# A change to a kernel

A Trainium2 kernel in raw Bass. Each change is traced through the code before it is run; then its result is given, and at the end why.

## The inputs

From the reference program:

~~~python
kernel_name = 'mk_xattn_seq_d4_seqx_r4_b56f73'
~~~

The reference program's inputs, by name, type and shape:

~~~text
x: float32 [4, 512, 512]
ctx_2048: float32 [4, 1601, 512]
mask_BxS2_bf1: bool [4, 1601]
mask_Bx1xSxS2_ff0: float32 [4, 1, 512, 1601]
mask_BxS2_ik0: int32 [4, 1601]
L0_xattn_ln1_w: float32 [512]
L0_xattn_ln1_b: float32 [512]
L0_xattn_ln2_w: float32 [512]
L0_xattn_ln2_b: float32 [512]
L0_xattn_maa_x: float32 [512]
L0_xattn_maa_w1: float32 [512, 160]
L0_xattn_maa_w2: float32 [5, 32, 512]
L0_xattn_maa_stack: float32 [5, 512]
L0_xattn_time_decay: float32 [512]
L0_xattn_decay_w1: float32 [512, 64]
L0_xattn_decay_w2: float32 [64, 512]
L0_xattn_faaaa: float32 [32, 16]
L0_xattn_Wr: float32 [512, 512]
L0_xattn_Wk: float32 [512, 512]
L0_xattn_Wv: float32 [512, 512]
L0_xattn_Wg: float32 [512, 512]
L0_xattn_Wo: float32 [512, 512]
L0_xattn_gn_w: float32 [512]
L0_xattn_gn_b: float32 [512]
L0_xattn_ffn_maa_k: float32 [512]
L0_xattn_ffn_maa_r: float32 [512]
L0_xattn_ffn_Wk: float32 [512, 512]
L0_xattn_ffn_Wr: float32 [512, 512]
L0_xattn_ffn_Wv: float32 [512, 512]
L1_xattn_Wq: float32 [512, 512]
L1_xattn_Wk: float32 [512, 512]
L1_xattn_Wv: float32 [512, 512]
L1_xattn_Wo: float32 [512, 512]
L1_xattn_ln_gamma: float32 [512]
L1_xattn_ln_beta: float32 [512]
L1_xattn_gate: float32 [1]
L2_xattn_Wq: float32 [512, 512]
L2_xattn_bq: float32 [512]
L2_xattn_Wk: float32 [512, 128]
L2_xattn_bk: float32 [128]
L2_xattn_Wv: float32 [512, 128]
L2_xattn_bv: float32 [128]
L2_xattn_Wo: float32 [512, 512]
L2_xattn_bo: float32 [512]
L2_xattn_gamma: float32 [512]
L2_xattn_beta: float32 [512]
L3_xattn_q_w: float32 [512, 512]
L3_xattn_q_b: float32 [512]
L3_xattn_kv_w: float32 [512, 1024]
L3_xattn_kv_b: float32 [1024]
L3_xattn_out_w: float32 [512, 512]
L3_xattn_out_b: float32 [512]
L3_xattn_postnorm_w: float32 [512]
L3_xattn_mlp_w1: float32 [512, 2048]
L3_xattn_mlp_b1: float32 [2048]
L3_xattn_mlp_w2: float32 [2048, 512]
L3_xattn_mlp_b2: float32 [512]
~~~

## The kernel

This version passes the check below. Parts that the changes do not touch are left out, as marked.

~~~python
from contextlib import ExitStack
import concourse.bass as bass
from concourse import mybir
F32, F16 = mybir.dt.float32, mybir.dt.float16
U8, I32 = mybir.dt.uint8, mybir.dt.int32
ALU, ACT, AX = mybir.AluOpType, mybir.ActivationFunctionType, mybir.AxisListType
P = 128
B, T, E = 4, 512, 512
C = E // P
S2 = 1601
KT = 512
FULL, TAIL = S2 // KT, S2 % KT
HS = 16
# ... lines 14 to 18 left out
    def sb(self, name, shape, dt=F32):
        return self.ctx.enter_context(self.nc.sbuf_tensor(f"{self.tag}_{name}", shape, dt))
    def ps(self, name, shape, dt=F32):
        return self.ctx.enter_context(self.nc.psum_tensor(f"{self.tag}_{name}", shape, dt))
    def sem(self, name):
        s = self.ctx.enter_context(self.nc.semaphore(f"{self.tag}_{name}"))
        self.sems.append(s)
        return s
# ... lines 27 to 36 left out
        self.eng, self.sem, self.n = eng, sem, 0
# ... lines 38 to 43 left out
        self.nc, self.pe, self.psum, self.product, self.drained, self.j = nc, pe, psum, product, drained, 0
# ... lines 45 to 55 left out
        self.nc, self.act, self.psum, self.product, self.drained, self.j = nc, act, psum, product, drained, 0
# ... lines 57 to 62 left out
def load_weights(sp, sem, pairs):
    for dst, src in pairs:
        sp.dma_start(dst, src).then_inc(sem, 16)
# ... lines 66 to 70 left out
def setup(nc, ctx, w):
    ph = Phase(nc, ctx, "const")
# ... lines 73 to 78 left out
    k["head"] = ph.sb("head", [P, P])
    k["headmean"] = ph.sb("headmean", [P, P])
    loaded, made, step, stored = ph.sem("loaded"), ph.sem("made"), ph.sem("step"), ph.sem("stored")
    with ExitStack() as short:
# ... lines 83 to 90 left out
        def _(sp):
            sp.dma_start(m8[:], w["mask1"]).then_inc(loaded, 16)
            sp.dma_start(m32[:], w["mask3"]).then_inc(loaded, 16)
            sp.dma_start(k["ident"][:], w["c_ident"]).then_inc(loaded, 16)
            sp.dma_start(k["head"][:], w["c_head"]).then_inc(loaded, 16)
# ... lines 96 to 101 left out
        def _(dve):
# ... lines 103 to 107 left out
            dve.wait_ge(loaded, 16 * 4)
            link(nc.vector.tensor_scalar(k["headmean"][:], k["head"][:], 1.0 / HS, None, ALU.mult))
            for m, row in ((m8, row1), (m32, row3)):
                link(nc.vector.tensor_copy(keep[:], m[:]))
                link(nc.vector.tensor_scalar(keep[:], keep[:], 0.0, MASKED, ALU.not_equal, ALU.mult))
                link(nc.vector.tensor_scalar(row[:], keep[:], MASKED, None, ALU.subtract))
# ... lines 114 to 116 left out
def rwkv_inputs(nc, w, k):
    with ExitStack() as ctx:
        ph = Phase(nc, ctx, "mix")
# ... lines 120 to 127 left out
        prev = ph.sb("prev", [P, B, C])
        x, dx, y = ([ph.sb(f"{n}{i}", [P, C, T]) for i in range(2)] for n in ("x", "dx", "y"))
        xn = [ph.sb(f"xn{i}", [P, C, T + 1]) for i in range(2)]
        u, sq = ph.sb("u", [P, C, T]), ph.sb("sq", [P, C, T])
# ... lines 132 to 142 stand in the diff
            ph.sem(n) for n in ("centred", "squared", "totalled", "shifted", "mixed", "decayed", "reduced", "marked", "made", "flagged"))
        ORDER = (1, 0, 2, 3, 4)
        OUTS = {"key": (0, "s_k", "Wk"), "decay2": (1, "s_w", None), "value": (2, "s_v", "Wv"), "recept": (3, "s_r", "Wr"),
                "gate": (4, "s_g", "Wg")}
        PLANES = B * C
        def order():
# ... lines 149 to 153 left out
            for b in range(B):
# ... lines 155 to 160 left out
                yield b, "value", range(C)
# ... lines 162 to 164 left out
                yield b, "recept", range(C)
                if more:
                    yield b + 1, "lora", range(2)
                yield b, "gate", range(0, 2)
                if more:
                    yield b + 1, "mix10", range(2 * C)
                yield b, "gate", range(2, C)
# ... lines 172 to 174 left out
        ends, total = {}, 0
        for b, what, part in order():
            total += len(part)
            ends[b, what] = total
        def out_index(b, what):
            return 5 * b + list(OUTS).index(what)
        with nc.Block() as block:
            @block.sync
            def _(sp):
# ... lines 184 to 191 left out
                def load_weight(sem, dst, src):
                    sp.dma_start(dst, src).then_inc(wloaded[sem], 16)
                load_x(0)
                for dst, src in ((lnw, "ln1_w"), (lnb, "ln1_b"), (mx, "maa_x"), (td, "time_decay"), (stack, "maa_stack")):
                    sp.dma_start(dst[:], w[src]).then_inc(small, 16)
# ... lines 197 to 209 left out
                for b in range(B):
                    for what in OUTS:
                        sp.wait_ge(drained, ends[b, what])
                        if what == "decay2":
# ... lines 214 to 219 stand in the diff
                                planes += 1
                        if what == "recept" and b + 2 < B:
                            load_x(b + 2)
                sp.wait_ge(made, 1)
# ... lines 224 to 229 stand in the diff
                group = Banks(nc, pe, psum, product, drained)
                def mix_two(i, j):
                    for c in range(C):
                        f = slice(c * P, (c + 1) * P)
                        if group.j >= 7:
                            pe.wait_ge(drained, group.j - 6)
                        for n in (i, j):
                            r = slice(32 * n, 32 * n + 32)
                            nc.tensor.matmul(psum[:, group.j % 8, :], w2[r, f], th[r, :], start=True, stop=True,
                                             tile_position=(32 * n, 0)).then_inc(product, 1)
# ... lines 240 to 283 left out
            def _(act):
                drain = Drains(nc, act, psum, product, drained)
                act.wait_ge(small, 16 * 6)
                for b, what, part in order():
# ... lines 288 to 302 left out
                    elif what in ("mix10", "mix23"):
                        pair = (1, 0) if what == "mix10" else (2, 3)
                        if b:
                            act.wait_ge(product, max(ends[b - 1, n] for n in (("decay1", "key") if what == "mix10" else ("value", "recept"))))
# ... lines 307 to 309 left out
                    elif what == "mix4":
                        if b:
                            act.wait_ge(product, ends[b - 1, "gate"])
                        for c in part:
                            drain(lerp[4][:, c, :], ACT.Identity, bias=stack[:, 4, c:c + 1])
                    elif what == "decay1":
                        drain(dh_[:], ACT.Tanh, m=64)
                    elif what == "masks":
                        drain(count[:], ACT.Identity, n=2 * PLANES)
                    else:
# ... lines 320 to 325 stand in the diff
                                drain(dst[:, o, :], ACT.Exp, bias=td[:, o:o + 1])
                            act.wait_ge(drained, ends[b, "decay2"])
                            nc.scalar.activation(dst[:], dst[:], ACT.Exp, scale=-1.0).then_inc(decayed, 1)
# ... lines 329 to 334 stand in the diff
                dve.wait_ge(small, 16 * 6)
                planes = 0
                def total_chunks(of):
                    link(nc.vector.tensor_tensor(sq[:, 0:2, :], of[:, 0:2, :], of[:, 2:C, :], ALU.add))
                    nc.vector.tensor_tensor(sq[:, 0, :], sq[:, 0, :], sq[:, 1, :], ALU.add).then_inc(totalled, 1)
# ... lines 340 to 342 left out
                for b, what, part in order():
                    xb, xnb, dxb = x[b % 2], xn[b % 2], dx[b % 2]
                    if what == "mean":
# ... lines 346 to 348 left out
                        nc.vector.tensor_tensor(xb[:], xb[:], bc(mean[:], C), ALU.subtract).then_inc(centred, 1)
                    elif what == "std":
# ... lines 351 to 359 left out
                                                         ALU.mult, ALU.add))
                        link(nc.vector.tensor_tensor(dxb[:], xnb[:, :, 0:T], xnb[:, :, 1:], ALU.subtract))
                        if b:
                            dve.wait_ge(product, ends[b - 1, "lora"])
                        for c in range(C):
# ... lines 365 to 370 stand in the diff
                            interpolate(b, i)
                    if what == "mix4" or b and what in ("mean", "mix23"):
                        more = PLANES if (b, what) == (B - 1, "mix4") else planes + (2 if what == "mix4" else 1)
                        for j in range(planes, more):
# ... lines 375 to 402 left out
def norm_steps(nc, dve, link, x, mean, centred_x, std, gamma, beta, out, drained, centred, mean_at, std_at, done, n=T):
    dve.wait_ge(drained, mean_at)
    nc.vector.tensor_tensor(centred_x[:, :, 0:n], x[:, :, 0:n], bc(mean[:, 0:n], C), ALU.subtract).then_inc(centred, 1)
# ... lines 406 to 412 left out
def split_store(sp, sem, w, name, b, rows, hi, lo, cols=slice(0, T)):
    n = cols.stop - cols.start if isinstance(cols, slice) else T
    for part, half in (("hi", hi), ("lo", lo)):
        dst = w[name + part].rearrange("(b c p) t -> b p c t", b=B, p=P)[b]
        sp.dma_start(dst[:, :, cols], half[:, :, 0:n]).then_inc(sem, 16)
def rwkv_outputs(nc, w, k):
    with ExitStack() as ctx:
        ph = Phase(nc, ctx, "ffn")
# ... lines 421 to 424 left out
        gate, g, sq, o, dx, mk, mr, kk, rr, oq = (big(n) for n in ("gate", "g", "sq", "o", "dx", "mk", "mr", "kk", "rr", "oq"))
# ... lines 426 to 430 left out
        small, rows, product, drained, step = (ph.sem(n) for n in ("small", "rows", "product", "drained", "step"))
# ... lines 432 to 466 left out
        ends, count = {}, 0
        for b, what, part in order():
            count += len(part)
            ends[b, what] = count
        with nc.Block() as block:
            @block.sync
            def _(sp):
# ... lines 474 to 477 left out
                def load_gate(b):
                    if b:
                        sp.wait_ge(gated, b)
                    sp.dma_start(gate[:], w["s_g"][b].rearrange("c p t -> p c t")).then_inc(gloaded, 16)
# ... lines 482 to 517 left out
            def _(pe):
# ... lines 519 to 533 left out
                def head_spread(b):
# ... lines 535 to 537 left out
                    for c in range(C):
                        nc.tensor.matmul(psum[:, group.j % 8, :], headrow[32 * c:32 * c + 32, :], gstd[32 * c:32 * c + 32, :],
                                         start=True, stop=True, tile_position=(32 * c, 0)).then_inc(product, 1)
# ... lines 541 to 574 left out
            def _(act):
# ... lines 576 to 581 left out
                for b, what, part in order():
# ... lines 583 to 610 left out
                    elif what == "key":
                        if b:
                            act.wait_ge(product, ends[b - 1, "value"])
# ... lines 614 to 637 left out
            def _(dve):
# ... lines 639 to 647 left out
                for b, what, part in order():
# ... lines 649 to 652 left out
                    if what == "gmean":
                        nc.vector.tensor_tensor(a[:], a[:], g[:], ALU.subtract).then_inc(gcentred, 1)
# ... lines 655 to 657 left out
                    elif what == "gspread":
# ... lines 659 to 664 left out
                        nc.vector.tensor_tensor(a[:], a[:], gate[:], ALU.mult).then_inc(gated, 1)
# ... lines 666 to 670 left out
                    elif what == "mean":
                        nc.vector.tensor_tensor(o[:], xb[:], bc(mean[:], C), ALU.subtract).then_inc(centred, 1)
                        dve.wait_ge(squared, b + 1)
                        total_chunks(sq)
                    elif what == "std":
# ... lines 676 to 685 left out
                        if b:
                            dve.wait_ge(product, ends[b - 1, "gate"])
# ... lines 688 to 696 left out
                    else:
# ... lines 698 to 700 left out
                        nc.vector.tensor_tensor(qlo[:], oq[:], qhi[:], ALU.subtract).then_inc(halved, 1)
# ... lines 702 to 705 left out
        self.hi, self.lo = hi, lo
# ... lines 707 to 717 left out
        self.first = PRELUDE + self.b * LOOP + self.i * LONG
# ... lines 719 to 742 left out
    if what in ("mean", "std"):
# ... lines 744 to 747 left out
def scan_and_keys(nc, w, k):
    with ExitStack() as ctx:
        ph = Phase(nc, ctx, "scan")
        STEPS, AFTER = B * C * HS, 8
        SR, ZR, VR, CR, PB = 4, 8, 4, 3, 5
# ... lines 753 to 755 left out
        ends, when, cost, count = {}, {}, {}, 0
        for t, what, m in group_order(tiles):
# ... lines 758 to 762 left out
        for t, what, m in group_order(tiles):
            host = tiles[max(0, t.t - 1) if what == "mean" else t.t]
            when[t.t, what, m] = host.first + int(host.steps * spent.get(host.t, 0.0) / cost[host.t])
            spent[host.t] = spent.get(host.t, 0.0) + group_cost(t, what)
        when[0, "mean", 0] = 7
        def end(t, what, m=None):
            return ends[t, what, {"k": C - 1, "v": len(tiles[t].width) - 1}[what[0]] if m is None and what != "k2" else m or 0]
# ... lines 770 to 776 stand in the diff
        S = [ph.sb(f"states{i}", [P, T + 1]) for i in range(SR)]
        Z = [ph.sb(f"z{i}", [P, T]) for i in range(ZR)]
        ruk, bv = ph.sb("ruk", [P, T]), ph.sb("bv", [P, T])
        o = [ph.sb(f"o{i}", [P, T]) for i in range(2)]
        W = {n: Halves(ph.sb(n + "h", [P, C, m], F16), ph.sb(n + "l", [P, C, m], F16))
             for n, m in (("Wk2", P), ("Wv2", P), ("k_w3", E), ("v_w3", E), ("Wk1", E), ("Wv1", E))}
        x = [ph.sb(f"x{i}", [P, C, KT]) for i in range(2)]
        xs = Halves(ph.sb("xh", [P, C, KT], F16), ph.sb("xl", [P, C, KT], F16))
        as_ = Halves(ph.sb("ah", [P, C, KT], F16), ph.sb("al", [P, C, KT], F16))
        xc, kf = ph.sb("xc", [P, C, KT]), ph.sb("kf", [P, C, KT])
        hi, lo = ([ph.sb(f"{n}{i}", [P, C, KT], F16) for i in range(2)] for n in ("hi", "lo"))
        k2f, k2hi, k2lo = ph.sb("k2f", [P, 1, KT]), ph.sb("k2hi", [P, 1, KT], F16), ph.sb("k2lo", [P, 1, KT], F16)
# ... lines 789 to 795 left out
        rows = {"bv2": Halves(ph.sb("bv2h", [1, P], F16), ph.sb("bv2l", [1, P], F16))}
        one = ph.sb("one", [1, P], F16)
        vb = ph.ps("vb", [P, VR, T])
        acc = ph.ps("acc", [P, T])
        psum = ph.ps("psum", [P, CR, KT])
        first, ready = ph.sem("first"), ph.sem("ready")
        loaded = [ph.sem(f"loaded{i}") for i in range(2)]
        spread, mul, scanned, seeded, zdone, reduced, rukdone, outdone = (
            ph.sem(n) for n in ("spread", "mul", "scanned", "seeded", "zdone", "reduced", "rukdone", "outdone"))
        stored = [ph.sem(f"stored{i}") for i in range(2)]
        product, drained, copied = ph.sem("product"), ph.sem("drained"), ph.sem("copied")
# ... lines 807 to 812 left out
        vstored = [ph.sem(f"valstored{i}") for i in range(4)]
# ... lines 814 to 817 left out
        def item(q, i):
            return q * ITEMS + i + (1 if i > PB else 0)
        def lane(i):
            return 4 * (i % 4) + i // 4
        with nc.Block() as block:
            @block.sync
            def _(sp):
                def load(q):
                    if q >= 2:
                        sp.wait_ge(outdone, q - 1)
# ... lines 828 to 833 stand in the diff
                def stage(j):
                    if j == 5:
                        sp.wait_ge(wlow, 3)
                    sp.dma_start(stages[j][1], chunked(w[stages[j][0]])).then_inc(staged[j], 16)
                def load_x(t):
# ... lines 839 to 843 left out
                def keys_out(t, nth, name, hi_, lo_):
                    sp.wait_ge(halves, 3 * t.t + nth)
                    for part, half in (("hi", hi_), ("lo", lo_)):
                        dst = rows_of(w[name + part], t.b)
                        sp.dma_start(dst[:, :, t.t0:t.t0 + t.n], half[:, :, 0:t.n]).then_inc(kstored[name], 16)
                def value_out(t, name, m, buf, sem):
                    sp.wait_ge(drained, end(t.t, name, m))
                    d = HS if name == "v2" else P
                    dst = w[name].rearrange("(b g) s d -> b s g d", b=B)[t.b, t.t0 + m * P:t.t0 + m * P + t.width[m]]
                    sp.dma_start(dst, buf[m][0:t.width[m]].rearrange("p (g d) -> p g d", d=d)).then_inc(sem, 16)
                def keys():
# ... lines 855 to 860 left out
                    for t in tiles:
# ... lines 862 to 869 left out
                        for m in range(len(t.width)):
                            yield when[t.t, "v3", m] + 2
                            value_out(t, "v3", m, v, vstored[m])
                        keys_out(t, 2, "k3", hi[0], lo[0])
                        for m in range(len(t.width)):
                            yield when[t.t, "v1", m] + 2
# ... lines 876 to 882 stand in the diff
                    sp.dma_start(vec[n][:], w[n]).then_inc(first, 16)
                for n in row:
                    sp.dma_start(row[n][:], w[n].unsqueeze(0)).then_inc(first, 16)
                for j in range(3):
# ... lines 887 to 903 left out
                for m in range(4):
                    of = sum(1 for t in tiles if m < len(t.width))
                    sp.wait_ge(v2stored[m], 16 * of)
                    sp.wait_ge(vstored[m], 32 * of)
            @block.tensor
# ... lines 909 to 922 stand in the diff
                    pe.wait_ge(mul, m + 1 - VR)
                    nc.tensor.matmul(vb[:, m % VR, :], head[:].rearrange("p d h -> p (d h)"), ruk[:], start=True, stop=True).then_inc(spread, 1)
                def reduce_four(g):
                    q, j = g // 4, g % 4
# ... lines 927 to 929 left out
                    for r in range(4):
                        ins = nc.tensor.matmul(acc[32 * r:32 * r + 32, :], red[:, j, :], Z[(4 * g + r) % ZR][:],
                                               start=j == 0, stop=j == 3, tile_position=(0, 32 * r))
                    ins.then_inc(reduced, 1)
                made = 0
                def group(pairs, m=P, n=KT):
# ... lines 936 to 938 left out
                    for i, (left, right) in enumerate(pairs):
# ... lines 940 to 944 left out
                def value_group(t, weight, half, m, bias=None, n=E):
                    wd = t.width[m]
                    pairs = split_pairs([(half[:, c, m * P:m * P + wd], W[weight][:, c, :]) for c in range(C)])
                    if bias is not None:
                        pairs += [(one[0:1, 0:wd], bias.hi[:]), (one[0:1, 0:wd], bias.lo[:])]
# ... lines 950 to 979 left out
                pe.wait_ge(first, 16 * 8)
# ... lines 981 to 995 left out
            def _(act):
                def seed(n):
# ... lines 998 to 1000 left out
                    nc.scalar.activation(S[n % SR][:, 0:1], s0[:, q, lane(i):lane(i) + 1], ACT.Identity).then_inc(seeded, 1)
                at = 0
                def drain(out, func, m=P, n=KT, also=None, **kw):
                    nonlocal at
                    act.wait_ge(product, at + 1)
                    if also is not None:
                        nc.scalar.activation(also, psum[0:m, at % CR, 0:n], func, **kw).then_inc(copied, 1)
                    nc.scalar.activation(out, psum[0:m, at % CR, 0:n], func, **kw).then_inc(drained, 1)
                    at += 1
                def weight_high(j):
                    name, stage = stages[j]
                    act.wait_ge(staged[j], 16)
                    nc.scalar.activation(W[name].hi[:], stage, ACT.Identity, scale=WSCALE).then_inc(whigh, 1)
# ... lines 1014 to 1021 left out
                def x_high(t):
# ... lines 1023 to 1025 left out
                    nc.scalar.activation(xs.hi[:, :, 0:t.n], x[t.t % 2][:, :, 0:t.n], ACT.Identity).then_inc(xhigh, 1)
# ... lines 1027 to 1044 left out
                def keys():
# ... lines 1046 to 1056 left out
                    for t in tiles:
# ... lines 1058 to 1074 left out
                        for o in range(C):
# ... lines 1076 to 1079 left out
                            drain(hi[0][:, o, 0:n], ACT.Identity, n=n, also=kf[:, o, 0:n], scale=1.0 / WSCALE, bias=vec["k_b3"][:, o:o + 1])
# ... lines 1081 to 1083 left out
                        for m, wd in enumerate(t.width):
                            yield when[t.t, "v3", m] + 1
                            if t.t:
                                act.wait_ge(vstored[m], 32 * sum(1 for s in tiles[:t.t] if m < len(s.width)))
# ... lines 1088 to 1097 left out
                        for o in range(C):
                            yield when[t.t, "k1", o] + 1
                            drain(hi[1][:, o, 0:n], ACT.Identity, n=n, also=kf[:, o, 0:n], scale=1.0 / WSCALE)
                            if o == 2 and after:
                                square(after)
                        for m, wd in enumerate(t.width):
                            yield when[t.t, "v1", m] + 1
                            act.wait_ge(vstored[m], 32 * sum(1 for s in tiles[:t.t] if m < len(s.width)) + 16)
                            drain(v[m][0:wd], ACT.Identity, m=wd, n=E, scale=1.0 / WSCALE)
                act.wait_ge(first, 16 * 8)
# ... lines 1108 to 1117 left out
            def _(pool):
                def weigh_state(n):
# ... lines 1120 to 1123 left out
                    nc.gpsimd.tensor_tensor(Z[n % ZR][:], src["r"][n // HS % 2][:], S[n % SR][:, 0:T], ALU.mult).then_inc(zdone, 1)
# ... lines 1125 to 1164 left out
            def _(dve):
                for j in range(4):
# ... lines 1167 to 1169 left out
                    nc.vector.tensor_copy(red[:, j, 8 * j:8 * j + 8], k["head"][:, 0:P:HS]).then_inc(ready, 1)
                dve.wait_ge(ready, 5)
                nc.vector.tensor_copy(head[:], k["head"][:, 0:P:HS].unsqueeze(1).broadcast_to([P, HS, 8])).then_inc(ready, 1)
                nc.vector.memset(one[:], 1.0).then_inc(ready, 1)
                dve.wait_ge(first, 16 * 8)
                for n in row:
                    nc.vector.tensor_scalar(rows[n].hi[:], row[n][:], WSCALE, None, ALU.mult).then_inc(ready, 1)
                dve.wait_ge(ready, 8)
                for n in row:
                    nc.vector.scalar_tensor_tensor(rows[n].lo[:], row[n][:], WSCALE, rows[n].hi[:], ALU.mult, ALU.subtract).then_inc(ready, 1)
# ... lines 1180 to 1186 stand in the diff
                    nc.vector.tensor_tensor(A[n % 2][:], src["k"][q % 2][:], vb[:, item(q, i) % VR, :], ALU.mult).then_inc(mul, 1)
                def scan(n):
                    q, i = divmod(n, HS)
                    dve.wait_ge(mul, item(q, i) + 1)
                    if n >= SR:
                        dve.wait_ge(zdone, n - SR + 1)
                    nc.vector.tensor_tensor_scan(S[n % SR][:, 1:], src["w"][q % 2][:], A[n % 2][:], s0[:, q, lane(i):lane(i) + 1],
                                                 ALU.mult, ALU.add).then_inc(scanned, 1)
                def weigh(q):
                    nc.vector.scalar_tensor_tensor(ruk[:], src["r"][q % 2][:], bonus[:, q % C:q % C + 1], src["k"][q % 2][:],
                                                   ALU.mult, ALU.mult).then_inc(rukdone, 1)
                def bonus_values(q):
                    m = q * ITEMS + PB + 1
                    dve.wait_ge(spread, m + 1)
                    if q:
                        dve.wait_ge(outdone, q)
                    nc.vector.tensor_tensor(bv[:], src["v"][q % 2][:], vb[:, m % VR, :], ALU.mult).then_inc(mul, 1)
# ... lines 1204 to 1208 left out
                def weight_low(j):
                    name, stage = stages[j]
                    dve.wait_ge(whigh, j + 1)
                    nc.vector.scalar_tensor_tensor(W[name].lo[:], stage, WSCALE, W[name].hi[:], ALU.mult, ALU.subtract).then_inc(wlow, 1)
                def centre(t):
# ... lines 1214 to 1219 left out
                    nc.vector.tensor_tensor(xc[:, :, 0:n], x[t.t % 2][:, :, 0:n], bc(mean[:, 0:n], C), ALU.subtract).then_inc(centred, 1)
                def x_low(t):
                    n = t.n
                    dve.wait_ge(xhigh, t.t + 1)
                    nc.vector.tensor_tensor(xs.lo[:, :, 0:n], x[t.t % 2][:, :, 0:n], xs.hi[:, :, 0:n], ALU.subtract).then_inc(xsplit, 1)
# ... lines 1225 to 1230 left out
                def a_low(t):
                    n = t.n
                    dve.wait_ge(scaled, 2 * C * (t.t + 1))
                    nc.vector.tensor_tensor(as_.lo[:, :, 0:n], xc[:, :, 0:n], as_.hi[:, :, 0:n], ALU.subtract).then_inc(asplit, 1)
                def key_low(t, name, full, hi_, lo_):
# ... lines 1236 to 1239 left out
                    nc.vector.tensor_tensor(lo_[:, :, 0:n], full[:, :, 0:n], hi_[:, :, 0:n], ALU.subtract).then_inc(halves, 1)
# ... lines 1241 to 1286 left out
def attention(nc, w, k, layer, add=False):
# ... lines 1288 to 1304 left out
    NB = 3
# ... lines 1306 to 1309 left out
    with ExitStack() as ctx:
        ph = Phase(nc, ctx, f"att{layer}{'m' if add else ''}")
# ... lines 1312 to 1317 left out
        part = ph.sb("part", [P, QUAD * C, PIECES])
# ... lines 1319 to 1321 left out
        recip, spread, out = ph.sb("recip", [P, T]), ph.sb("spread", [P, T]), ph.sb("out", [P, T])
# ... lines 1323 to 1332 left out
        fixed, loaded = ph.sem("fixed"), [ph.sem(f"loaded{i}") for i in range(NB)]
# ... lines 1334 to 1361 left out
        def load(sp, j, i):
            def go(dst, src):
                sp.dma_start(dst, src).then_inc(loaded[i], 16)
# ... lines 1365 to 1381 left out
        def run(j, steps, left=None):
# ... lines 1383 to 1389 left out
            with nc.Block() as block:
                @block.sync
                def _(sp):
# ... lines 1393 to 1424 left out
                    for i in range(NB):
                        if loads(i, len(plan)):
                            sp.wait_ge(loaded[i], 16 * LOADS * loads(i, len(plan)))
                @block.tensor
                def _(pe):
                    seen1 = 0
                    for s, (p2, p1, _) in enumerate(plan):
                        def pass1():
                            i = p1[1]
                            if loads(i, s):
                                pe.wait_ge(loaded[i], 16 * LOADS * loads(i, s))
# ... lines 1436 to 1451 left out
                        if p2:
# ... lines 1453 to 1464 left out
                            def mix(t):
# ... lines 1466 to 1470 left out
                                for h in range(QUAD):
                                    v0 = 0 if KH == 1 else 32 * h
                                    ins = nc.tensor.matmul(sums[32 * h:32 * h + 32, 0, :], V[i][0:kw, t, v0:v0 + 32],
                                                           pr[0:kw, h, :], start=t == 0, stop=t == NT - 1,
                                                           tile_position=(0, 32 * h))
                                ins.then_inc(mixdone, 1)
                            def denominators(of):
# ... lines 1478 to 1481 left out
                                for h in range(QUAD):
                                    ins = nc.tensor.matmul(sums[32 * h:32 * h + 32, 1, :], k["ones"][:, 0:32],
                                                           acc[of % 2][:, h, :], start=True, stop=True,
                                                           tile_position=(0, 32 * h))
# ... lines 1486 to 1507 left out
                def _(act):
                    for s, (p2, p1, _) in enumerate(plan):
# ... lines 1510 to 1515 left out
                        for kt in range(NT if p2 else 0):
# ... lines 1517 to 1524 left out
                            for h in range(QUAD):
                                n = g * QUAD + h
                                act.wait_ge(masked if add else shifted, n + 1)
                                src = summed if add else scores2
# ... lines 1529 to 1551 left out
                def _(dve):
# ... lines 1553 to 1578 left out
                    for s, (p2, p1, _) in enumerate(plan):
                        def pass1():
                            for u in range(UNITS):
# ... lines 1582 to 1585 left out
                                dst, src = part[:, h * C + c, piece:piece + 1], scores1[:, n % RING1, 0:k1 - k0]
# ... lines 1587 to 1662 left out
def cross_attention(nc, w, k, layer):
# ... lines 1664 to 1697 left out
    with ExitStack() as ctx:
        ph = Phase(nc, ctx, f"att{layer}")
# ... lines 1700 to 1704 left out
        part = [ph.sb(f"part{i}", [P, QUAD * C, PIECES]) for i in range(2)]
# ... lines 1706 to 1712 left out
        spread = ph.sb("spread", [P, T])
# ... lines 1714 to 1720 left out
        loaded = [ph.sem(f"loaded{i}") for i in range(NB)]
# ... lines 1722 to 1727 left out
        gathered, summed, inverted, parked, broadcast, weighed, normed = (
            ph.sem(n) for n in ("gathered", "summed", "inverted", "parked", "broadcast", "weighed", "normed"))
# ... lines 1730 to 1733 left out
        with nc.Block() as block:
# ... lines 1735 to 1814 left out
            def _(pe):
# ... lines 1816 to 1852 left out
                def mix(s, kt):
# ... lines 1854 to 1859 left out
                    for h in range(QUAD):
                        ins = nc.tensor.matmul(sums[32 * h:32 * h + 32, :], V[s % 2][0:kw(kt), kt, 32 * h:32 * h + 32],
                                               prob[g % NP][0:kw(kt), h, :], start=kt == 0, stop=kt == NT - 1,
                                               tile_position=(0, 32 * h))
# ... lines 1864 to 2032 left out
def queries_and_grouped(nc, w, k):
# ... lines 2034 to 2039 left out
    SIDES, EACH = 2, QUAD // 2
# ... lines 2041 to 2057 left out
    ends = {}
    for e, (what, b) in enumerate(order()):
        ends[what, b] = (e + 1) * C
# ... lines 2061 to 2068 left out
    with ExitStack() as ctx:
        ph = Phase(nc, ctx, "att2")
# ... lines 2071 to 2074 left out
        part = [ph.sb(f"part{i}", [P, SIDES, EACH * C, PIECES]) for i in range(2)]
# ... lines 2076 to 2080 left out
        spread = ph.sb("spread", [P, T])
        out = [ph.sb(f"out{i}", [P, T]) for i in range(2)]
        W = {n: ph.sb(n, [P, C, E]) for n in ("Wo1", "Wq2")}
        bq, gate = ph.sb("bq", [P, C]), ph.sb("gate", [P, 1])
# ... lines 2085 to 2091 left out
        product, drained, step = ph.sem("product"), ph.sem("drained"), ph.sem("step")
# ... lines 2093 to 2095 left out
        loaded = [ph.sem(f"loaded{i}") for i in range(NB)]
# ... lines 2097 to 2100 left out
        gathered, inverted, parked, broadcast, normed = (
            ph.sem(n) for n in ("gathered", "inverted", "parked", "broadcast", "normed"))
# ... lines 2103 to 2105 left out
        with nc.Block() as block:
            @block.sync
            def _(sp):
# ... lines 2109 to 2123 left out
                def load_queries(s):
                    i, q0 = s % NB, s * QUAD * dh
                    sp.wait_ge(qstored, 32 * (s // 8 + 1))
                    for a in range(SIDES):
                        for n, (qp, kp) in enumerate(HALF):
                            r = slice(64 * a + n * dh, 64 * a + (n + 1) * dh)
                            src = w[f"q2{qp}"][q0:q0 + QUAD * dh].rearrange("(e a d) t -> a d e t", e=EACH, a=SIDES)
# ... lines 2131 to 2213 left out
            def _(pe):
                freed, taken = {}, 0
                def take(what, sem, value):
# ... lines 2217 to 2221 left out
                    freed[b] = (sem, value)
# ... lines 2223 to 2228 left out
                def pass1():
                    due = 0
                    for p in range(N * UNITS):
                        q, u = divmod(p, UNITS)
                        i = q % NB
                        if u == 0:
                            pe.wait_ge(loaded[i], 16 * LOADS * (q // NB + 1))
# ... lines 2236 to 2319 left out
            def _(act):
# ... lines 2321 to 2333 left out
                nc.scalar.activation(gate[:], gate[:], ACT.Tanh).then_inc(step, 1)
# ... lines 2335 to 2337 left out
                for what, b in order():
# ... lines 2339 to 2344 left out
                    for c in range(C):
                        act.wait_ge(product, j + 1)
                        if what == "out":
                            nc.scalar.activation(y[:, c, :], lower[:, j % (RING2 + 1), :], ACT.Identity, scale=gate[:]).then_inc(drained, 1)
# ... lines 2349 to 2373 left out
            def _(pool):
                def normalise(s):
# ... lines 2376 to 2380 left out
                    nc.gpsimd.tensor_tensor(out[i][:], sums_sb[i][:], spread[:], ALU.mult).then_inc(normed, 1)
# ... lines 2382 to 2384 left out
            def _(dve):
# ... lines 2386 to 2402 left out
                def finish_mid(what, b):
# ... lines 2404 to 2407 left out
                    else:
# ... lines 2409 to 2411 left out
                        nc.vector.tensor_tensor(qlo[:], query[:], qhi[:], ALU.subtract).then_inc(halved, 1)
# ... lines 2413 to 2419 left out
                for g in range(G):
                    s, kt = divmod(g, NT)
# ... lines 2422 to 2435 left out
        attention(nc, w, k, 2, add=True)
def scratch(nc, w):
    def dram(name, shape, dt=F32):
        w[name] = nc.dram_tensor(name, shape, dt).ap()
# ... lines 2440 to 2445 stand in the diff
        dram(n, [B, E, T])
    for n in ("o1", "o2", "o3"):
        dram(n, [B * E, T])
    for j in (1, 2, 3):
        for part in ("hi", "lo"):
            dram(f"q{j}{part}", [B * E, T], F16)
    for j, rows in ((1, E), (2, P), (3, E)):
        for part in ("hi", "lo"):
            dram(f"k{j}{part}", [B * rows, S2], F16)
    for part in ("hi", "lo"):
        dram(f"kx{part}", [B * E, T], F16)
    dram("v1", [B * QUAD, S2, P])
    dram("v2", [B * 8, S2, HS])
    dram("v3", [B * QUAD, S2, P])
    dram("vx", [B * QUAD, T, P])
    dram("tops", [QUAD * C, P], F16)
    dram("anymask", [1, 1], I32)
    dram("tops_f32", [QUAD * C, P])
    dram("recips", [2, QUAD, T])
def between_1_2(nc, w, k):
    with ExitStack() as ctx:
        ph = Phase(nc, ctx, "mid1")
        W = {n: ph.sb(n, [P, C, E]) for n in ("Wo1", "Wq2")}
        bq, gate = ph.sb("bq", [P, C]), ph.sb("gate", [P, 1])
        o, x = ([ph.sb(f"{n}{b}", [P, C, T]) for b in range(B)] for n in ("o", "x"))
        y, q = ph.sb("y", [P, C, T]), ph.sb("q", [P, C, T])
        qhi, qlo = ph.sb("qhi", [P, C, T], F16), ph.sb("qlo", [P, C, T], F16)
        psum = ph.ps("psum", [P, 8, T])
        small, wloaded = ph.sem("small"), [ph.sem(f"wloaded{i}") for i in range(2)]
        product, drained, step = ph.sem("product"), ph.sem("drained"), ph.sem("step")
# ... lines 2476 to 2484 left out
        ends, count = {}, 0
        for what, b in order():
            count += C
            ends[what, b] = count
        with nc.Block() as block:
            @block.sync
            def _(sp):
# ... lines 2492 to 2503 left out
                sp.dma_start(gate[:], w["gate1"].unsqueeze(0).broadcast_to([P, 1])).then_inc(small, 16)
# ... lines 2505 to 2531 left out
            def _(act):
                drain = Drains(nc, act, psum, product, drained)
                act.wait_ge(small, 32)
                nc.scalar.activation(gate[:], gate[:], ACT.Tanh).then_inc(step, 1)
                nc.scalar.activation(bq[:], bq[:], ACT.Identity, scale=HS ** -0.5).then_inc(step, 1)
                act.wait_ge(step, 2)
                for what, b in order():
                    if what == "out":
                        if b:
                            act.wait_ge(added, b)
                        for c in range(C):
                            drain(y[:, c, :], ACT.Identity, scale=gate[:])
# ... lines 2544 to 2552 left out
            def _(dve):
                for what, b in order():
# ... lines 2555 to 2558 left out
                    else:
# ... lines 2560 to 2562 left out
                        nc.vector.tensor_tensor(qlo[:], q[:], qhi[:], ALU.subtract).then_inc(halved, 1)
        ph.renew()
def latents_and_attention(nc, w, k):
# ... lines 2566 to 2608 left out
    ends, count = {}, 0
    for what, b, *part in order():
        count += 1 if what in ("mean", "std") else len(part[0]) if part else C
        ends[what, b] = count
# ... lines 2613 to 2620 left out
    with ExitStack() as ctx:
        ph = Phase(nc, ctx, f"att{layer}")
        Q = [ph.sb(f"q{i}", [P, QUAD, T], F16) for i in range(NB)]
        K = [ph.sb(f"k{i}", [P, QUAD, NK], F16) for i in range(2)]
        part = [ph.sb(f"part{i}", [P, QUAD * C, PIECES]) for i in range(2)]
# ... lines 2626 to 2628 left out
        with ExitStack() as first:
# ... lines 2630 to 2634 left out
            hi, lo = ([mid.sb(f"{n}{i}", [P, C, T], F16) for i in range(2)] for n in ("hi", "lo"))
# ... lines 2636 to 2646 left out
        spread = ph.sb("spread", [P, T])
# ... lines 2648 to 2652 left out
        small, product, drained, step = ph.sem("small"), ph.sem("product"), ph.sem("drained"), ph.sem("step")
# ... lines 2654 to 2658 left out
        qstored, kstored, vstored = ph.sem("qstored"), ph.sem("kstored"), ph.sem("valstored")
        fixed, cleared = ph.sem("fixed"), ph.sem("cleared")
        loaded = [ph.sem(f"loaded{i}") for i in range(NB)]
# ... lines 2662 to 2667 left out
        gathered, summed, inverted, parked, broadcast, weighed, normed = (
            ph.sem(n) for n in ("gathered", "summed", "inverted", "parked", "broadcast", "weighed", "normed"))
# ... lines 2670 to 2673 left out
        with nc.Block() as block:
            @block.sync
            def _(sp):
# ... lines 2677 to 2687 left out
                def store_values(b):
                    sp.wait_ge(drained, ends["value", b])
                    for i in range(C):
                        dst = w["vx"].rearrange("(b g) s d -> b s g d", b=B)[b, i * P:(i + 1) * P]
                        sp.dma_start(dst, v[:, i, :].rearrange("p (g d) -> p g d", g=QUAD)).then_inc(vstored, 16)
                def start_weights(n):
                    sp.dma_start(W[n][:], chunked(w[n])).then_inc(wloaded[n], 16)
                def load_keys(s):
# ... lines 2696 to 2699 left out
                    for n, (qp, kp) in enumerate(HALF):
                        r = slice(n * dh, (n + 1) * dh)
                        sp.dma_start(Q[i][r], w[f"q{layer}{qp}"][rows].rearrange("(h d) t -> d h t", d=dh)).then_inc(loaded[i], 16)
                        sp.dma_start(K[i][r, :, latents:],
                                     w[f"k{layer}{kp}"][rows].rearrange("(h d) t -> d h t", d=dh)).then_inc(loaded[i], 16)
# ... lines 2705 to 2806 left out
            def _(pe):
# ... lines 2808 to 2846 left out
                def mix(s, kt):
# ... lines 2848 to 2853 left out
                    for h in range(QUAD):
                        ins = nc.tensor.matmul(sums[32 * h:32 * h + 32, :], V[s % 2][0:kw(kt), kt, 32 * h:32 * h + 32],
                                               prob[g % NP][0:kw(kt), h, :], start=kt == 0, stop=kt == NT - 1,
                                               tile_position=(0, 32 * h))
# ... lines 2858 to 3071 left out
            def _(dve):
# ... lines 3073 to 3096 left out
                def finish_dense(what, b):
# ... lines 3098 to 3107 left out
                    elif what == "std":
# ... lines 3109 to 3111 left out
                        if b >= 2:
                            dve.wait_ge(xstored[b % 2], 16 * (b // 2))
                            dve.wait_ge(product, ends["value", b - 2])
# ... lines 3115 to 3117 left out
                    else:
# ... lines 3119 to 3122 left out
                        nc.vector.tensor_tensor(lo[nth][:], qk[:], hi[nth][:], ALU.subtract).then_inc(halved, 1)
# ... lines 3124 to 3140 left out
                dve.wait_ge(vstored, 16 * C * B)
# ... lines 3142 to 3155 left out
def final(nc, w, k, out):
    with ExitStack() as ctx:
        ph = Phase(nc, ctx, "mlp")
# ... lines 3159 to 3166 left out
        small, product, drained, step = ph.sem("small"), ph.sem("product"), ph.sem("drained"), ph.sem("step")
        wloaded = {n: ph.sem(f"{n}_loaded") for n in ("wo", "w1", "w2")}
        oloaded, xloaded = ([ph.sem(f"{n}loaded{i}") for i in range(2)] for n in ("o", "x"))
# ... lines 3170 to 3182 left out
        ends, count = {}, 0
        for b, what, part in order():
# ... lines 3185 to 3318 left out
def layout(inputs):
# ... lines 3320 to 3340 left out
    for n in ("ln1_w", "ln1_b", "ln2_w", "ln2_b", "maa_x", "maa_w1", "maa_stack", "time_decay", "decay_w1",
              "decay_w2", "gn_w", "gn_b", "ffn_maa_k", "ffn_maa_r"):
        o[n] = np.ascontiguousarray(L0[n])
    for n in ("Wq", "Wk", "Wv", "Wo"):
        o[n + "1"] = tr(L1[n])
    for n in ("ln_gamma", "ln_beta", "gate"):
        o[n + "1"] = np.ascontiguousarray(L1[n])
    for n, a in L2.items():
        o[n + "2"] = np.ascontiguousarray(a)
    kv, kvb = L3.pop("kv_w"), L3.pop("kv_b")
    for j, n in enumerate("kv"):
        o[n + "_w3"] = np.ascontiguousarray(kv.reshape(E, E, 2)[..., j])
        o[n + "_b3"] = np.ascontiguousarray(kvb.reshape(E, 2)[..., j])
    for n, a in L3.items():
        o[n + "3"] = np.ascontiguousarray(a)
    o["mask1"] = np.ascontiguousarray(g["mask_BxS2_bf1"]).view(np.uint8)
    o["mask3"] = np.ascontiguousarray(g["mask_BxS2_ik0"])
    am = g["mask_Bx1xSxS2_ff0"][:, 0]
    o["mask2"] = np.ascontiguousarray(am)
    o["mask2_t"] = tr(am)
    i = np.arange(P)
    head, pos = i // HS, i % HS
    same = (head[:, None] == head[None, :])
    for n in ("ln1_w", "ln1_b", "ln2_w", "ln2_b", "maa_x", "time_decay", "gn_w", "gn_b", "ffn_maa_k", "ffn_maa_r", "faaaa",
              "ln_gamma1", "ln_beta1", "bq2", "bk2", "bo2", "gamma2", "beta2", "q_b3", "k_b3", "out_b3", "postnorm_w3",
              "mlp_b13", "mlp_b23"):
        o[n] = col(o[n])
    o["maa_stack"] = np.ascontiguousarray(o["maa_stack"].reshape(5, C, P).transpose(2, 0, 1))
# ... lines 3369 to 3375 stand in the diff
    o["c_ones"] = np.ones((P, 16, HS), np.float32)
    return o
~~~

## The check

Each version is built for the chip and then run in the instruction-level simulator with its race detector on. The run must end, and the outputs must be finite and agree with the reference within bounds. A version can fail by a data race, a semaphore race, a deadlock, NaN or inf, wrong values, a read of memory that it has not written, or a refusal by the build. The simulator fills memory that was never written with NaN and refuses most reads of bytes that still belong to an earlier tile.

## Change 1, to the kernel above

~~~diff
--- before.py
+++ after.py
@@ -132,11 +132,13 @@
         lerp = [ph.sb(f"lerp{i}", [P, C, T]) for i in range(5)]
         mean, rstd = ph.sb("mean", [P, T]), ph.sb("rstd", [P, T])
         th, thg, dh_ = ph.sb("th", [P, T]), ph.sb("thg", [32, T]), ph.sb("dh", [64, T])
+        vhi, vlo = ph.sb("vhi", [P, C, T], F16), ph.sb("vlo", [P, C, T], F16)
         plane = [ph.sb(f"plane{i}", [P, S2]) for i in range(2)]
         extremes, odd, count = (ph.sb(n, [P, 2 * B * C]) for n in ("extremes", "odd", "count"))
         seen, flag = ph.sb("seen", [P, 1]), ph.sb("flag", [P, 1], I32)
         psum = ph.ps("psum", [P, 8, T])
         small, product, drained, step = ph.sem("small"), ph.sem("product"), ph.sem("drained"), ph.sem("step")
+        vrounded, vsplit, vstored = ph.sem("vrounded"), ph.sem("vsplit"), ph.sem("vstored")
         wloaded = {n: ph.sem(f"{n}_loaded") for n in ("w1", "w2", "dw", "Wk", "Wv", "Wr", "Wg")}
         xloaded, stored, ploaded = ([ph.sem(f"{n}{i}") for i in range(2)] for n in ("xloaded", "stored", "ploaded"))
         centred, squared, totalled, shifted, mixed, decayed, reduced, marked, made, flagged = (
@@ -214,6 +216,10 @@
                             sp.wait_ge(decayed, b + 1)
                         n = out_index(b, what)
                         sp.dma_start(w[OUTS[what][1]][b].rearrange("c p t -> p c t"), y[n % 2][:]).then_inc(stored[n % 2], 16)
+                        if what == "value":
+                            sp.wait_ge(vsplit, b + 1)
+                            for name, part in (("s_vhi", vhi), ("s_vlo", vlo)):
+                                sp.dma_start(w[name][b].rearrange("c p t -> p c t"), part[:]).then_inc(vstored, 16)
                         for _ in range({"value": 1, "recept": 1, "gate": 2}.get(what, 0)):
                             if planes < PLANES:
                                 load_plane(planes)
@@ -224,6 +230,7 @@
                 sp.dma_start(w["anymask"], flag[0:1, :]).then_inc(flagged, 16)
                 for i in range(2):
                     sp.wait_ge(stored[i], 16 * 5 * B // 2)
+                sp.wait_ge(vstored, 32 * B)
                 sp.wait_ge(flagged, 16)
             @block.tensor
             def _(pe):
@@ -320,6 +327,8 @@
                         n = out_index(b, what)
                         if n >= 2 and part.start == 0:
                             act.wait_ge(stored[n % 2], 16 * (n // 2))
+                            if what == "gate":
+                                act.wait_ge(vsplit, b + 1)
                         dst = y[n % 2]
                         if what == "decay2":
                             for o in part:
@@ -329,6 +338,11 @@
                         else:
                             for o in part:
                                 drain(dst[:, o, :], ACT.Silu if what == "gate" else ACT.Identity)
+                            if what == "value":
+                                act.wait_ge(drained, ends[b, "value"])
+                                if b:
+                                    act.wait_ge(vstored, 32 * b)
+                                nc.scalar.activation(vhi[:], dst[:], ACT.Identity).then_inc(vrounded, 1)
             @block.vector
             def _(dve):
                 link = Chain(dve, step)
@@ -365,6 +379,11 @@
                             ins = nc.vector.scalar_tensor_tensor(u[:, c, :], dxb[:, c, :], mx[:, c:c + 1], xnb[:, c, 1:],
                                                                  ALU.mult, ALU.add)
                             link(ins) if c < C - 1 else ins.then_inc(shifted, 1)
+                    elif what == "recept":
+                        dve.wait_ge(vrounded, b + 1)
+                        if b:
+                            dve.wait_ge(vstored, 32 * b)
+                        nc.vector.tensor_tensor(vlo[:], y[out_index(b, "value") % 2][:], vhi[:], ALU.subtract).then_inc(vsplit, 1)
                     elif what in ("mix10", "mix23", "mix4"):
                         dve.wait_ge(drained, ends[b, what])
                         for i in {"mix10": (1, 0), "mix23": (2, 3), "mix4": (4,)}[what]:
@@ -770,7 +789,8 @@
         src = {n: [ph.sb(f"{n}{i}", [P, T]) for i in range(2)] for n in "rkvw"}
         s0 = ph.sb("initial", [P, B * C, HS])
         bonus = ph.sb("bonus", [P, C])
-        sel = ph.sb("sel", [P, HS, P])
+        pick = ph.sb("pick", [P, HS // 2, P], F16)
+        vs = [ph.sb(f"vs{i}", [P, 2, T], F16) for i in range(2)]
         red = ph.sb("red", [P, 4, 32])
         head = ph.sb("headt", [P, HS, 8])
         A = [ph.sb(f"a{i}", [P, T]) for i in range(2)]
@@ -828,6 +848,10 @@
                     for n in "rkw":
                         sp.dma_start(src[n][q % 2][:], w["s_" + n][q // C, q % C]).then_inc(loaded[q % 2], 16)
                     sp.dma_start(src["v"][q % 2][:], w["s_v"][q // C, q % C].rearrange("(h d) t -> d h t", d=HS)).then_inc(loaded[q % 2], 16)
+                    for part, name in enumerate(("s_vhi", "s_vlo")):
+                        for g in range(2):
+                            of = w[name][q // C, q % C].rearrange("(h g d) t -> g d h t", g=2, d=HS // 2)[g]
+                            sp.dma_start(vs[q % 2][64 * part:64 * part + 64, g, :], of).then_inc(loaded[q % 2], 16)
                 def store(q):
                     sp.wait_ge(outdone, q + 1)
                     sp.dma_start(w["s_att"][q // C, q % C].rearrange("(h d) t -> d h t", d=HS), o[q % 2][:]).then_inc(stored[q % 2], 16)
@@ -876,7 +900,7 @@
                             value_out(t, "v1", m, v, vstored[m])
                         keys_out(t, 3, "k1", hi[1], lo[1])
                 load(0)
-                sp.dma_start(sel[:], w["c_sel"].rearrange("(h d) s p -> d h (s p)", d=HS)).then_inc(first, 16)
+                sp.dma_start(pick[:], w["c_pick"]).then_inc(first, 16)
                 sp.dma_start(s0[:], w["state"].rearrange("b (c p) d -> p (b c) d", p=P)).then_inc(first, 16)
                 sp.dma_start(bonus[:], column(w["faaaa"])).then_inc(first, 16)
                 for n in vec:
@@ -909,14 +933,14 @@
             def _(pe):
                 def spread_pair(q, i):
                     if i == 0:
-                        pe.wait_ge(loaded[q % 2], 64 * (q // 2 + 1))
+                        pe.wait_ge(loaded[q % 2], 128 * (q // 2 + 1))
                     m = item(q, i)
                     if m + 1 >= VR:
                         pe.wait_ge(mul, m + 2 - VR)
                     for i in (i, i + 1):
-                        r = 32 * (lane(i) // 4)
-                        nc.tensor.matmul(vb[:, item(q, i) % VR, :], sel[r:r + 32, lane(i), :], src["v"][q % 2][r:r + 32, :],
-                                         start=True, stop=True, tile_position=(r, 0)).then_inc(spread, 1)
+                        g, d = divmod(lane(i), HS // 2)
+                        nc.tensor.matmul(vb[:, item(q, i) % VR, :], pick[:, d, :], vs[q % 2][:, g, :],
+                                         start=True, stop=True).then_inc(spread, 1)
                 def bonus_product(q):
                     pe.wait_ge(rukdone, q + 1)
                     m = q * ITEMS + PB + 1
@@ -1180,7 +1204,7 @@
                 def outer(n):
                     q, i = divmod(n, HS)
                     if i == 0:
-                        dve.wait_ge(loaded[q % 2], 64 * (q // 2 + 1))
+                        dve.wait_ge(loaded[q % 2], 128 * (q // 2 + 1))
                     dve.wait_ge(spread, item(q, i) + 1)
                     if n >= 2:
                         dve.wait_ge(scanned, n - 1)
@@ -2440,6 +2464,8 @@
     for n in "rkvwg":
         dram("s_" + n, [B, C, P, T])
     dram("s_att", [B, C, P, T])
+    for part in ("hi", "lo"):
+        dram("s_v" + part, [B, C, P, T], F16)
     for n in ("km1", "km3"):
         dram(n, [B, QUAD, S2], F16)
     for n in ("x1", "x2", "x3"):
@@ -3369,7 +3395,8 @@
     o["c_ident"] = np.eye(P, dtype=np.float32)
     o["c_head"] = same.astype(np.float32)
     d = np.arange(HS)
-    o["c_sel"] = (same[:, None, :] & (pos[:, None, None] == d[None, :, None])).astype(np.float32)
+    held, at = i % 8, i // 8 % 8
+    o["c_pick"] = ((at[:, None, None] == np.arange(8)[None, :, None]) & (held[:, None, None] == head[None, None, :])).astype(np.float16)
     o["c_red"] = (same[:, None, :] & (pos[None, None, :] == d[None, :, None])).astype(np.float32)
     o["c_q"] = np.full((QUAD * T,), MASKED, np.float16)
     o["c_k"] = np.full((QUAD * (S2 + T),), -1.0, np.float16)
~~~

### Trace

1. The diff, hunk by hunk.
 - Mix phase buffers: adds `vhi`, `vlo` [P, C, T] F16 and semaphores `vrounded`, `vsplit`, `vstored`.
 - Mix SP: after the "value" store, waits `vsplit` and stores both halves, all ahead of the plane loads.
 - Mix SP tail: waits `vstored` 32*B.
 - Mix ACT: "gate" also waits `vsplit`.
 - Mix ACT: "value" ends with a rounding into `vhi`.
 - Mix DVE: new "recept" branch writes `vlo`.
 - Scan buffers: `sel` replaced by `pick` F16 and two `vs` F16.
 - Scan SP: `load(q)` gains four DMAs; `pick` is loaded in place of `sel`.
 - Scan PE: wait 64 becomes 128; matmul on `pick`, `vs` with all 128 rows.
 - Scan DVE: wait 64 becomes 128.
 - Scratch: `s_vhi`, `s_vlo` F16.
 - Layout: `c_sel` becomes `c_pick`.

2. Does `y` survive until both new readers finish? Value of b has n = 5b+2, so for b=0 it is `y[0]`; the next user is n=4, gate. Gate's first part has start 0 and n>=2, so `act.wait_ge(vsplit, b + 1)` runs. `vsplit` follows `vrounded`, which follows the ACT read. The old value store is covered by `stored[n % 2]` at 16*(n//2). The reuse of `y` closes there.

3. Are `vhi` and `vlo` ordered? ACT waits `drained` at `ends[b, "value"]` before reading `dst`, so its own earlier drains are complete. DVE waits `vrounded` b+1 before reading `vhi` and `y`. SP waits `vsplit` b+1 before storing. For b=1, both writers wait `vstored` 32, the full count of both DMAs of b=0. SP issues batch b+1's stores only after these waits, so increments from two batches do not mix. Data order holds.

4. Can those waits always be met? SP at value 0 now runs `sp.wait_ge(vsplit, 1)` before the line `for _ in range({"value": 1, "recept": 1, "gate": 2}.get(what, 0))`, which loads a mask plane. `vsplit` reaches 1 only when DVE reaches its "recept" item of b=0. The question is whether DVE needs a plane from that delayed load before then.

5. DVE consumption comes from the printed code: `if what == "mix4" or b and what in ("mean", "mix23")`, with two planes at mix4 (in the last batch all that remain) and one at a later batch's mean or mix23. The printed end of `order()` goes `recept` of b, then `b + 1, "lora"`, gate 0 to 2, `b + 1, "mix10"`, gate 2 to C. Mean and std of b+1 must precede lora of b+1, since lora consumes the shifted input that std produces. Nothing printed lies between recept and that lora. So mean of batch 1 comes before recept 0. Mix4 of batch 0 must precede gate 0, and the printed lines from recept to gate have no mix4, so it also precedes recept 0.

6. Count for b=0. Before its "recept" item DVE works mix4(0), two planes, and mean(1), one plane: planes 0, 1 and 2 in either order. SP's loop for key and decay2 loads no planes, because `.get(what, 0)` gives 0. The first loop load is after value 0. There are only two buffers, `plane0` and `plane1`, so a preload without reuse can supply only planes 0 and 1; plane 2 overwrites the buffer of plane 0. The preload lines, 197 to 209, and the body of the plane reduction, 375 onward, are left out. The guard `if planes < PLANES` fits a preload: 4 loads per batch over 4 batches already make 16, so it is needed when some come earlier.

7. With two preloaded, the old schedule matches: value 0 loads plane 2 for the third plane of step 6, recept 0 loads plane 3 for mix23(1), gate 0 loads planes 4 and 5 for later items. Under the change, DVE stands in the third plane of step 6 waiting for plane 2; SP stands at `vsplit` 1 before it issues plane 2; `vsplit` 1 is behind the plane wait in DVE's queue. That is a cycle. A preload of one or none makes it worse.

8. Could a later trip or a different preload avoid it? Batch 1 before recept 1 consumes 2+1 (batch 0), then mix23(1), mix4(1) and mean(2): seven planes. Loads available before `vsplit` 2 are the preload plus 4. A preload of three would be needed, with SP waiting mid-startup for a reduction to free plane 0. That is possible but unlikely. The Trainium skill on the VectorE says the engine queue is strict FIFO, so the recept subtraction cannot overtake the plane work.

9. Scan phase. `load` now issues 3+1+4 = 8 DMAs, 128 per visit, matching both waits. `vs[q % 2]` is reloaded after `outdone` q-1, later than the last spread of q-2. Half `part` fills partitions 64*part + 8*d + h; `pick` has `held` = p%8 = h and `at` = p//8%8 = d, and selects columns of head h. `divmod(lane(i), 8)` gives g and d, in agreement with the split "(h g d)". The sum over both halves gives hi+lo in fp32. Both operands are F16 on 128 rows, legal for TensorE.

10. Space: scan drops `sel` at 16*128*4 = 8192 bytes and adds 2048 for `pick` plus 4096 for `vs`, a net saving. The mix phase grows by 8192 bytes; its total cannot be formed because weight buffers are left out. `s_vhi`, `s_vlo` are declared under the names SP writes, and SP's tail waits `vstored` 128, all 8 DMAs.

11. Weighing: the value split, its buffers and the selection matrix hold up. The fault is the placement of the `vsplit` wait ahead of the plane load, with the DVE subtraction queued behind work needing that plane. It depends on no timing, only on the hidden preload being at most two planes, which the two buffers support. The forecast is a hang in the mix phase at batch 0.

Verdict before the run: it deadlocks (chance of passing: 17 in 100).

### Result

The version deadlocked.

~~~text
DeadlockException: Deadlock detected!
simulate(): machine quiescent with 25 timeline(s) still parked — deadlock:
  core 0 I-1371: parked on SemWait { wait: SyncWait { sync_type: semaphore, id: 122, ant_name: Some("mix_ploaded0"), wait_mode: sem_ge_imm, wait_value: Some(32), wait_reg: None }, receive_overhead_ns: 7 }
  core 0 I-147: parked on SemWait { wait: SyncWait { sync_type: semaphore, id: 109, ant_name: Some("mix_vsplit"), wait_mode: sem_ge_imm, wait_value: Some(1), wait_reg: None }, receive_overhead_ns: 0 }
  core 0 I-1572: parked on SemWait { wait: SyncWait { sync_type: semaphore, id: 96, ant_name: Some("barrier_Pool_Activation_PE_DVE_SP_gather"), wait_mode: sem_ge_imm, wait_value: Some(4), wait_reg: None }, receive_overhead_ns: 8 }
[cut]
~~~

## Trying a fix

Steps 6 and 7 found it: `mix_ploaded0` at 32 is plane 2, whose load stands behind SP's `mix_vsplit` at 1. Moving the wait past value's load is insufficient: `mix4` of batch 3 drains all 16 planes, likely needing recept 3's load. The stores must follow that.

~~~diff
--- before.py
+++ after.py
@@ -217,8 +217,4 @@
                         n = out_index(b, what)
                         sp.dma_start(w[OUTS[what][1]][b].rearrange("c p t -> p c t"), y[n % 2][:]).then_inc(stored[n % 2], 16)
-                        if what == "value":
-                            sp.wait_ge(vsplit, b + 1)
-                            for name, part in (("s_vhi", vhi), ("s_vlo", vlo)):
-                                sp.dma_start(w[name][b].rearrange("c p t -> p c t"), part[:]).then_inc(vstored, 16)
                         for _ in range({"value": 1, "recept": 1, "gate": 2}.get(what, 0)):
                             if planes < PLANES:
@@ -227,4 +223,8 @@
                         if what == "recept" and b + 2 < B:
                             load_x(b + 2)
+                        if what == "recept":
+                            sp.wait_ge(vsplit, b + 1)
+                            for name, part in (("s_vhi", vhi), ("s_vlo", vlo)):
+                                sp.dma_start(w[name][b].rearrange("c p t -> p c t"), part[:]).then_inc(vstored, 16)
                 sp.wait_ge(made, 1)
                 sp.dma_start(w["anymask"], flag[0:1, :]).then_inc(flagged, 16)
~~~

With two planes likely preloaded, 3, 7 and 11 planes are loaded after value of batches 0 to 2, and 16 after recept 3, which covers DVE's work before each `recept`. The halves keep their contents until `vstored`, still 32 per batch and 128 in all; ACT and DVE wait for it in the next batch. Hidden order lines and the scan phase, which the first hang kept from running, are the remaining risk. Chance of passing: 86 in 100.

The patched version passed the check.

The run confirms that the moved wait ends the hang and that the scan phase and the outputs hold in the simulator; the patched version was not run on a chip. The patch cures the fault, and the half stores now queue behind recept's store and loads. Just before `load_x(b + 2)` was another place. The preload of two is a guess at left-out lines, and no run tested the smaller move that the cause calls insufficient.

## Why change 1 failed

The deciding rule comes from the code: a wait must not precede, on its own queue, the DMA that its producer needs. Before the change, the printed code had no wait between value's store and its plane load, and the wait for `drained` ahead of that store did not depend on DVE's later "recept" item.

A chip would hang too: the waits are part of the program, and the Trainium skill on debugging hangs lists an unsatisfiable set of semaphore waits as a cause. Not run on hardware.

The trace in hindsight. The forecast was right. Steps 4 to 7 hold and decided it. Step 8 leans on the strict FIFO of the VectorE queue, which is found on the Trainium skill's PSUM page. Its search for a later trip stops at batch 1. In batch 3, `mix4` takes all planes up to 16 before DVE's "recept". With two preloaded, only 2 + 3 * 4 + 1 = 15 are loaded after value 3, so the last one waits for recept 3's load. That count is for the wait moved just past value's load. For change 1 as made, a preload of three gives 3 + 3 * 4 = 15 planes before the `vsplit` wait of batch 3, where 16 are needed. So the preload of three in step 8 would pass batch 1 but still hang in batch 3, and step 11 is wrong that the fault needs a preload of at most two.

Recounted: 1+1+2 = 4 loads per batch; 3+1+2+1 = 7 planes before recept 1; 8 DMAs give 128; 8192 bytes drop against 2048 + 4096 added.

Steps 6 to 8 rested on the left-out preload and plane-reduction lines, and step 5 inferred the place of mean(1) and mix4(0) from data flow. The message agrees with them: a wait for 32 on `mix_ploaded0` is for the second load of buffer 0. The clean findings of steps 2, 3, 9 and 10 agree with the patched version, which keeps those lines and only moves SP's wait and half stores.

To carry over. When a new semaphore wait goes into an in-order DMA-issuing queue, list the loads issued after it and check, in the last batch too, that the engine raising the semaphore needs none of them first, counting its earlier items against the buffers already loaded.
